# A change to a kernel

A Trainium2 kernel in raw Bass. Each change is traced through the code before it is run; then its result is given, and at the end why.

## The inputs

From the reference program:

~~~python
kernel_name = 'mk_seq_postln_d1_jaxref_r8_65ff3b'
~~~

The reference program's inputs, by name, type and shape:

~~~text
L0_attn_hidden_states: float32 [2, 1024, 128]
L0_attn_Wq: float32 [128, 128]
L0_attn_bq: float32 [128]
L0_attn_Wk: float32 [128, 128]
L0_attn_bk: float32 [128]
L0_attn_Wv: float32 [128, 128]
L0_attn_bv: float32 [128]
L0_ffn_ln1_g: float32 [128]
L0_ffn_ln1_b: float32 [128]
L0_ffn_ln2_g: float32 [128]
L0_ffn_ln2_b: float32 [128]
L0_ffn_wq: float32 [128, 128]
L0_ffn_bq: float32 [128]
L0_ffn_wk: float32 [128, 128]
L0_ffn_bk: float32 [128]
L0_ffn_wv: float32 [128, 128]
L0_ffn_bv: float32 [128]
L0_ffn_wo: float32 [128, 128]
L0_ffn_bo: float32 [128]
L0_ffn_gate_w: float32 [128, 8]
L0_ffn_gate_b: float32 [8]
L0_ffn_w1: float32 [8, 128, 512]
L0_ffn_b1: float32 [8, 512]
L0_ffn_w2: float32 [8, 512, 128]
L0_ffn_b2: float32 [8, 128]
~~~

## The kernel

This version passes the check below. Parts that the changes do not touch are left out, as marked.

~~~python
from contextlib import ExitStack
import numpy as np
import concourse.bass as bass
from concourse import mybir
ALU = mybir.AluOpType
ACT = mybir.ActivationFunctionType
AX_X = mybir.AxisListType.X
F32 = mybir.dt.float32
BF16 = mybir.dt.bfloat16
P = 128
B, SEQ, HS = 2, 1024, 128
H, D = 16, 8
BLK = 64
TT = SEQ // P
G = B * TT
E, F = 8, 512
FC = F // P
PAIRS = H // 2
UNITS = B * PAIRS
SLOTS = G + E
UB = 4
SLOT = 64
MROW = 6 * D
SCALE = float(np.float32(1.0 / np.sqrt(D)))
EPS = 1e-5
HI, MID, LO = (0, 0), (3, 1), (5, 2)
AGAIN = ((0, 1, 0), (0, 2, 0), (0, 4, 3), (1, 3, 0), (1, 5, 0), (1, 4, 1))
def block_col(i):
    return BLK * {0: 0, SEQ // BLK - 1: 1, 1: SEQ // BLK - 1}.get(i, i)
def mm(bank, rows, col, left, right):
    return dict(bank=bank, rows=rows, col=col, left=left, right=right)
ALL, LOW, UPP = (0, P), (0, BLK), (BLK, P)
class Layer:
    pass
def full_layer():
    L = Layer()
# ... lines 37 to 56 left out
def block_layer():
    L = Layer()
# ... lines 59 to 81 left out
    def single(j, col):
        return [mm(0, LOW, col, (block_col(2 * j + 2), BLK), (j * P + BLK, BLK)),
                mm(0, UPP, col, (block_col(2 * j - 1), BLK), (j * P, BLK))]
    def single_v(h, e, j, col):
        q0, q1 = j * P, j * P + BLK
        return [(h, q0 // 512, e, (col, BLK), "upp", block_col(2 * j - 1) // P, q0 % 512),
                (h, q1 // 512, e, (col, BLK), "low", block_col(2 * j + 2) // P, q1 % 512)]
    t1, t6 = block_col(2) // P, block_col(13) // P
    tiles, groups = [], []
    for kind in range(6):
# ... lines 92 to 138 left out
    tiles.append(dict(n=2 * P, mms=mms))
# ... lines 140 to 147 left out
def mark_ends(L):
    flat = [(g, i, m[:2]) for g, gr in enumerate(L.av_groups) for i, m in enumerate(gr["mms"])]
    first, last = {}, {}
    for g, i, key in flat:
        first.setdefault(key, (g, i))
        last[key] = (g, i)
    for g, gr in enumerate(L.av_groups):
        gr["mms"] = [m + (first[m[:2]] == (g, i), last[m[:2]] == (g, i)) for i, m in enumerate(gr["mms"])]
    return L
def unit_acts(L, li):
    S, acts = L.slots, []
    for u in range(UNITS):
        acts += [(u * S + e, 0, "EXP", u, e) for e in range(len(L.exp_tiles))]
        t0 = (u - 1) * S - L.lead
        acts += [(t0 + s, 1, "MAX", u, m) for m, s in enumerate(L.max_slot)]
        acts += [(u * S + s, 2, "AV", u, g) for g, s in enumerate(L.av_slot)]
        acts += [(u * S + L.av_slot[-1], 3, "OE", u, 0)]
        acts += [(t0 + S + L.at["MT"], 4, "MT", u, 0), ((u + 1) * S + L.at["OT"], 5, "OT", u, 0)]
        acts += [((u - 1) * S + L.at["V"], 8, "V", u, 0)]
        acts += [(t0 - L.at["K"], 6, "K", u, 0), (t0 - L.at["Q"], 7, "Q", u, 0)]
    return [(t, p, kind, li, u, k) for t, p, kind, u, k in acts]
QKV_STEPS = [("XT", 0, 0), ("XT", 1, 2)] + [("PJ", t, 3 + t) for t in range(TT)] + \
    [("PART", (0, 0), 8), ("PART", (0, 1), 9), ("PART", (1, 0), 12), ("PART", (0, 2), 13), ("PART", (0, 3), 15),
     ("PART", (1, 1), 16), ("PART", (1, 2), 18), ("PART", (1, 3), 20)]
NORM_STEPS = [("RES", 0, 0), ("SUM", 0, 4), ("ROOT", 0, 6), ("SCALE", 0, 8), ("SUM", 1, 12), ("ROOT", 1, 14),
              ("SCALE", 1, 16), ("AFFINE", 0, 20)]
def between(steps, li, b, t0, pace):
    return [(t0 + pace * t, 9, kind, li, b, k) for kind, k, t in steps]
def plan(layers):
    A, F = layers
    RA, RF = 4, 3
    t_f = UNITS * A.slots * RA + 40
    acts = [(RA * a[0],) + a[1:] for a in unit_acts(A, 0)]
    acts += [(t_f + RF * a[0],) + a[1:] for a in unit_acts(F, 1)]
    acts += between(QKV_STEPS, 0, 1, -34 * RA, 5)
    half = PAIRS * A.slots * RA
    acts += between(NORM_STEPS, 1, 0, half + 20 * RA, 4)
    acts += between(QKV_STEPS, 1, 0, half + 40 * RA, 5)
    acts += between(NORM_STEPS, 1, 1, t_f + 12 * RF, 6)
    acts += between(QKV_STEPS, 1, 1, t_f + 56 * RF, 9)
    acts.sort()
    for kind in ("K", "Q", "MAX", "MT", "EXP", "AV", "OE", "OT", "V"):
        mine = [a[3:] for a in acts if a[2] == kind]
        assert mine == sorted(mine)
    shared, before = {}, None
    for _, _, kind, li, u, k in acts:
        if kind in ("K", "Q", "MT", "OT", "XT", "PJ"):
            shared[kind, li, u, k] = before
            before = (kind, li, u, k)
    parts, start, rounds = [], -10 ** 9, 2
    for L, r, t0 in ((A, RA, 0), (F, RF, t_f)):
        lo, span = t0 + r * L.cut, r * UB * L.slots
        parts.append((start, lo, 0))
        body = [a for a in acts if lo <= a[0] < lo + span]
        for i in range(1, rounds):
            again = [(t + i * span, p, kind, li, u + i * UB, x) for t, p, kind, li, u, x in body]
            assert again == [a for a in acts if lo + i * span <= a[0] < lo + (i + 1) * span]
            first = [a[2:] for a in body if a[2:] in shared][0]
            assert shared[first][0] == shared[again[[a[2:] for a in body].index(first)][2:]][0]
        parts.append((lo, lo + span, rounds))
        start = lo + rounds * span
    parts.append((start, 10 ** 9, 0))
    return [([a[2:] for a in acts if lo <= a[0] < hi], rounds) for lo, hi, rounds in parts], shared
def build(nc, x, Wq, bq, Wk, bk, Wv, bv, ln1_g, ln1_b, ln2_g, ln2_b, fwq, fbq, fwk, fbk, fwv, fbv, fwo, fbo,
          gate_w, gate_b, w1, b1, w2, b2, out):
    LAYERS = [mark_ends(block_layer()), mark_ends(full_layer())]
    PARTS, SHARED = plan(LAYERS)
    with ExitStack() as ctx:
        def sb(name, shape, dt=F32):
            return ctx.enter_context(nc.sbuf_tensor(name, shape, dt))
        def pb(name, shape, dt=F32):
            return ctx.enter_context(nc.psum_tensor(name, shape, dt))
        def sem(name):
            return ctx.enter_context(nc.semaphore(name))
        X = sb("X", [P, G, HS])
        X1 = sb("X1", [P, G, HS])
        CTX = sb("CTX", [P, TT, B, H * D])
        XT = sb("XT", [P, G * P])
        QKV = sb("QKV", [P, G, 2 * HS])
        VST = sb("VST", [P, TT, B, H * D])
        QK = sb("QK", [P, 2, TT, B, H, SLOT], BF16)
        WQKV = sb("WQKV", [P, 3 * HS])
        WF = sb("WF", [P, 3 * HS])
        BIAS = sb("BIAS", [P, 2, 3 * HS])
        WO = sb("WO", [P, HS])
        GW = sb("GW", [P, E])
        ROWS = sb("ROWS", [P, 5, HS])
        GB = sb("GB", [P, E])
        B1R = sb("B1R", [E * FC, P])
        B1T = sb("B1T", [P, E * FC])
        IDF = sb("IDF", [P, P])
        IDB = sb("IDB", [P, P], BF16)
        QT = [sb(f"QT{i}", [P, SEQ], BF16) for i in range(UB)]
        KT = [sb(f"KT{i}", [P, 2, SEQ], BF16) for i in range(UB)]
        VB = [sb(f"VB{i}", [P, 3, TT, 2, 32]) for i in range(2)]
        PR = sb("PR", [P, 13, 512])
        NM = [sb(f"NM{i}", [P, 2 * TT]) for i in range(2)]
        NR = [sb(f"NR{i}", [P, 2 * TT]) for i in range(2)]
        MS = [sb(f"MS{i}", [P, 2, 3, TT], BF16) for i in range(2)]
        MT = [sb(f"MT{i}", [6 * TT, P], BF16) for i in range(2)]
        OS = sb("OS", [P, 512])
        WRAW = OS[:, 0:3 * HS].rearrange("p (i c) -> p i c", i=3)
        RS = sb("RS", [P, 2 * TT])
        ST = sb("ST", [P, G, 6])
        MV = sb("MV", [P, G, 2])
        VE = sb("VE", [P, G])
        SD = sb("SD", [P, G])
        RD = sb("RD", [P, G])
        NMR = sb("NMR", [P, TT])
        LG = sb("LG", [P, G, E])
        LE = sb("LE", [P, G, E])
        LM = sb("LM", [P, G])
        OH = sb("OH", [P, G, E])
        RANK = sb("RANK", [P, E])
        PREF = sb("PREF", [P, G, E])
        CUM = [sb(f"CUM{i}", [P, G, E]) for i in range(2)]
        TOT = sb("TOT", [P, G, E])
        TL = sb("TL", [P, E])
        EN = [sb(f"EN{i}", [P, E]) for i in range(2)]
        S128 = sb("S128", [P, E])
        POSF = sb("POSF", [P, G])
        POS = sb("POS", [P, G], mybir.dt.uint32)
        EJF = sb("EJF", [P, SLOTS])
        EJ = sb("EJ", [P, SLOTS], mybir.dt.int32)
        CMP = sb("CMP", [P, SLOTS, E])
        JC = sb("JC", [P, SLOTS])
        KC = sb("KC", [P, G])
        TRI = sb("TRI", [P, P])
        ONES = sb("ONES", [P, P])
# ... lines 277 to 281 left out
        XSB = free[:, o:o + SLOTS * HS].rearrange("p (s n) -> p s n", n=HS)
        YSB = free[:, o + SLOTS * HS:o + 2 * SLOTS * HS].rearrange("p (s n) -> p s n", n=HS)
        H1 = [PR[:, i, :] for i in range(3)]
        HT = [PR[:, 3 + i, :] for i in range(3)]
        XST = PR[:, 6:6 + SLOTS // 4, :].rearrange("p a b -> p (a b)")
        XC = PR[:, 12, 0:3 * P]
        MOE = CTX[:].rearrange("p t b c -> p (t b) c")
        ZERO = VST[:].rearrange("p t b c -> p (t b) c")
        XS = nc.dram_tensor("sorted_rows", (SLOTS * P, HS), F32).ap()
        YS = nc.dram_tensor("sorted_results", (SLOTS * P, HS), F32).ap()
        HN2 = QKV[:].rearrange("p g c -> p (g c)")[:, 0:G * HS].rearrange("p (g c) -> p g c", g=G)
        PM = [pb(f"PM{i}", [P, 1024]) for i in range(2)]
        PE = [pb(f"PE{i}", [P, 512]) for i in range(2)]
        PO = pb("PO", [P, 512])
        PX = pb("PX", [P, 512])
        PXB = PX[:].bitcast(BF16)
        YB = [PE[0][:, 0:HS], PE[1][:, 0:HS], PM[0][:, 0:HS]]
        TB = [PX, PO, PM[1][:, 512:1024]]
        PMR = [PM[i // 2][:, 512 * (i % 2):512 * (i % 2) + 512] for i in range(4)]
# ... lines 301 to 306 left out
        s_part = sem("s_part"); s_rem = [sem(f"s_rem{b}") for b in range(B)]
        s_parts = [sem(f"s_parts{b}") for b in range(B)]
        s_trans = sem("s_trans"); s_qk = sem("s_qk"); s_k1 = sem("s_k1")
        s_maxmm = sem("s_maxmm"); s_max = sem("s_max"); s_split = sem("s_split")
        s_mt = sem("s_mt"); s_mte = sem("s_mte"); s_mrow = sem("s_mrow")
        s_sc = sem("s_sc"); s_exp = sem("s_exp"); s_v = sem("s_v")
        s_av = sem("s_av"); s_oe = sem("s_oe"); s_ot = sem("s_ot"); s_rs = sem("s_rs"); s_ctx = sem("s_ctx")
        s_dve = sem("s_dve")
        s_var = sem("s_var"); s_std = sem("s_std"); s_stat = sem("s_stat"); s_norm = sem("s_norm")
        s_res = sem("s_res"); s_aff = sem("s_aff")
        s_wo = sem("s_wo"); s_gate = sem("s_gate"); s_oh = sem("s_oh")
        s_count = sem("s_count"); s_pos = sem("s_pos"); s_zero = sem("s_zero"); s_zeroed = sem("s_zeroed")
        s_tri = sem("s_tri"); s_jc = sem("s_jc"); s_we = sem("s_we"); s_scat = sem("s_scat"); s_xs = [sem(f"s_xs{i}") for i in range(SLOTS // 8)]
        s_xc = sem("s_xc"); s_h = sem("s_h"); s_he = sem("s_he"); s_ht = sem("s_ht"); s_hte = sem("s_hte")
        s_y = sem("s_y"); s_ye = sem("s_ye"); s_ys = sem("s_ys"); s_back = sem("s_back")
        s_fin = sem("s_fin")
        NCONST = UB + 3 * TT + E
        NX = [len(L.exp_tiles) for L in LAYERS]
        NMX = [len(L.max_steps) for L in LAYERS]
        NAV = [len(L.av_groups) for L in LAYERS]
        BX = [0, UNITS * NX[0]]
        BM = [0, UNITS * NMX[0]]
        BA = [0, UNITS * NAV[0]]
        BU = [0, UNITS]
        def wait(eng, s, value):
            if not (isinstance(value, int) and value <= 0):
                eng.wait_ge(s, value)
        def run(eng, do):
            for acts, rounds in PARTS:
                if not rounds:
                    for kind, li, u, k in acts:
                        do(kind, li, u, u, k)
                else:
                    with eng.Fori(0, rounds) as r:
                        for kind, li, u, k in acts:
                            do(kind, li, u, r * UB + u, k)
        def part(w, t0, b, place):
            return QK[:, w, t0:t0 + 4, b, :, place * D:(place + 1) * D]
        def rest(q, w):
            return QKV[:, 4 * q:4 * q + 4, w * HS:(w + 1) * HS].rearrange("p t (h d) -> p t h d", d=D)
        PART_ORDER = {0: [(0, 0), (1, 0), (0, 2), (1, 2)]}
        for b_ in (1, 2, 3):
            PART_ORDER[b_] = [k for kind, k, _ in QKV_STEPS if kind == "PART" and k[1] in (0, 2)]
        def part_count(li, b, k):
            return 2 * (4 * (2 * li + b) + PART_ORDER[2 * li + b].index(k) + 1)
        def kt_free(eng, li, u):
            if isinstance(u, int) and u < UB:
                wait(eng, s_sc, BX[li] + (u - UB + 1) * NX[0])
            else:
                eng.wait_ge(s_sc, BX[li] + (u - UB + 1) * NX[li])
        block = ctx.enter_context(nc.Block())
        @block.sync
        def _(sp):
            for b in range(B):
                xb = x[b]
                g = b * TT
                sp.dma_start(X[:, g + 1:g + 7, :], xb[P:7 * P, :].rearrange("(j p) c -> p j c", p=P)).then_inc(s_x[b], 16)
                for t, half, blk in ((0, 0, 0), (0, 1, 15), (7, 0, 14), (7, 1, 1)):
                    sp.dma_start(X[half * BLK:(half + 1) * BLK, g + t, :],
                                 xb[blk * BLK:(blk + 1) * BLK, :]).then_inc(s_x[b], 16)
            for i, w in enumerate((Wq, Wk, Wv)):
                sp.dma_start(WRAW[:, i, :], w[:, :]).then_inc(s_w, 16)
            for i, v in enumerate((bq, bk, bv, fbq, fbk, fbv)):
                sp.dma_start(BIAS[:, i // 3, (i % 3) * HS:(i % 3 + 1) * HS], v.partition_broadcast(P)).then_inc(s_w, 16)
            for i, w in enumerate((fwq, fwk, fwv)):
                sp.dma_start(WF[:, i * HS:(i + 1) * HS], w[:, :]).then_inc(s_small, 16)
            sp.dma_start(WO[:], fwo[:, :]).then_inc(s_small, 16)
            sp.dma_start(GW[:], gate_w[:, :]).then_inc(s_small, 16)
            sp.dma_start(GB[:], gate_b.partition_broadcast(P)).then_inc(s_small, 16)
            for i, v in enumerate((ln1_g, ln1_b, ln2_g, ln2_b, fbo)):
                sp.dma_start(ROWS[:, i, :], v.partition_broadcast(P)).then_inc(s_small, 16)
            sp.dma_start(B1R[:], b1.rearrange("e (c f) -> (e c) f", f=P)).then_inc(s_small, 16)
            sp.wait_ge(s_zero, 1)
            for i in range(SLOTS // 8):
                sp.dma_start(XS[i * 8 * P:(i + 1) * 8 * P, :].rearrange("(s p) n -> p s n", p=P),
                             ZERO[:, 0:8, :]).then_inc(s_zeroed, 16)
            def do(kind, li, u0, u, k):
                if kind == "MT":
                    sp.wait_ge(s_mte, BU[li] + u + 1)
                    for h in range(2):
                        row = h * SLOT + MROW
                        sp.dma_start(QT[u0 % UB][row:row + 3, :].rearrange("s (t q) -> s t q", t=TT),
                                     MT[u0 % 2][h * 3 * TT:(h + 1) * 3 * TT, :]).then_inc(s_mrow, 16)
            run(sp, do)
            sp.wait_ge(s_trans, 4 * UNITS)
            sp.dma_start(W1A, w1.rearrange("e h f -> h e f")).then_inc(s_we, 16)
            sp.dma_start(W2A, w2.rearrange("e (c f) n -> f (e c) n", f=P)).then_inc(s_we, 16)
            sp.dma_start(B2A, b2.rearrange("e n -> (e n)").partition_broadcast(P).rearrange("p (e n) -> p e n", n=HS)
                         ).then_inc(s_we, 16)
            sp.wait_ge(s_scat, 16 * G)
            for i in range(SLOTS // 8):
                sp.dma_start(XSB[:, 8 * i:8 * i + 8, :],
                             XS[i * 8 * P:(i + 1) * 8 * P, :].rearrange("(s p) n -> p s n", p=P)).then_inc(s_xs[i], 16)
            for i in range(SLOTS // 3):
                sp.wait_ge(s_ye, 3 * (i + 1) + 3)
                sp.dma_start(YS[i * 3 * P:(i + 1) * 3 * P, :].rearrange("(s p) n -> p s n", p=P),
                             YSB[:, 3 * i:3 * i + 3, :]).then_inc(s_ys, 16)
            for b in range(B):
                g = b * TT
                sp.wait_ge(s_fin, (b + 1) * TT)
                ob = out[b]
                sp.dma_start(ob[P:7 * P, :].rearrange("(j p) c -> p j c", p=P), X1[:, g + 1:g + 7, :]).then_inc(s_out, 16)
                for t, half, blk in ((0, 0, 0), (0, 1, 15), (7, 0, 14), (7, 1, 1)):
                    sp.dma_start(ob[blk * BLK:(blk + 1) * BLK, :],
                                 X1[half * BLK:(half + 1) * BLK, g + t, :]).then_inc(s_out, 16)
            sp.wait_ge(s_out, 16 * 5 * B)
        @block.gpsimd
        def _(pool):
            nc.gpsimd.memset(IDF[:], 0.0).then_inc(s_rank, 1)
            nc.gpsimd.memset(IDB[:], 0.0).then_inc(s_rank, 1)
            pool.wait_ge(s_rank, 2)
            for t in (IDF, IDB):
                nc.gpsimd.affine_select(out=t[:], in_=t[:], compare_op=ALU.not_equal, fill=1.0, base=0,
                                        pattern=[[-1, P]], channel_multiplier=1).then_inc(s_ident, 1)
            nc.gpsimd.memset(ONES[:], 1.0).then_inc(s_tri, 1)
            nc.gpsimd.memset(TRI[:], 1.0).then_inc(s_tri, 1)
            pool.wait_ge(s_tri, 2)
            nc.gpsimd.affine_select(out=TRI[:], in_=TRI[:], compare_op=ALU.is_gt, fill=0.0, base=0,
                                    pattern=[[1, P]], channel_multiplier=-1).then_inc(s_tri, 1)
            for j in range(SLOTS):
                nc.gpsimd.memset(JC[:, j:j + 1], float(j)).then_inc(s_jc, 1)
            pool.wait_ge(s_jc, SLOTS)
            nc.gpsimd.tensor_scalar(KC[:], JC[:, 0:G], float(P), None, ALU.mult).then_inc(s_jc, 1)
            pool.wait_ge(s_ident, 2)
            n = 0
            for i in range(2):
                for kind, rows in enumerate((ALL, ALL, LOW, UPP)):
                    if kind == 0:
                        nc.gpsimd.memset(VB[i][:], 0.0).then_inc(s_init, 1)
                    else:
                        nc.gpsimd.memset(VB[i][rows[0]:rows[1], kind - 1, :, :, D:D + 1], 1.0).then_inc(s_init, 1)
                    n += 1
                    pool.wait_ge(s_init, n)
            def do(kind, li, u0, u, k):
                L = LAYERS[li]
                if kind == "RES":
                    pool.wait_ge(s_x[u], 16 * 5)
                    pool.wait_ge(s_ctx, 2 * PAIRS * (u + 1))
                    xb = X[:, u * TT:(u + 1) * TT, :]
                    nc.gpsimd.tensor_tensor(xb, xb, CTX[:, :, u, :], ALU.add).then_inc(s_res, 1)
                if kind == "AFFINE":
                    if u == 0:
                        pool.wait_ge(s_small, 16 * 12)
                    pool.wait_ge(s_norm, 2 * TT * (u + 1))
                    xb = X[:, u * TT:(u + 1) * TT, :]
                    nc.gpsimd.tensor_tensor(xb, xb, ROWS[:, 0:1, :].broadcast_to([P, TT, HS]), ALU.mult).then_inc(s_aff, 1)
                    pool.wait_ge(s_aff, u + 1)
                    nc.gpsimd.tensor_tensor(xb, xb, ROWS[:, 1:2, :].broadcast_to([P, TT, HS]), ALU.add).then_inc(s_src, 1)
                if kind == "PART" and k[1] == 1:
                    q = 2 * u + k[0]
                    pool.wait_ge(s_proje, 2 * (G * li + 4 * q + 4))
                    pool.wait_ge(s_part, part_count(li, u, (k[0], 0)))
                    for w in range(2):
                        nc.gpsimd.tensor_tensor(rest(q, w), rest(q, w), part(w, 4 * k[0], u, HI[w]),
                                                ALU.subtract).then_inc(s_rem[u], 1)
                if kind == "V":
                    pool.wait_ge(s_proje, 2 * (G * li + (G if u0 >= L.late["V"] else TT)))
                    wait(pool, s_av, (u - 1) * NAV[li] + BA[li] if not isinstance(u, int) or u >= 2
                         else BA[li] + (u - 1) * NAV[0])
                    src = VST[:].rearrange("p t b c -> p t (b c)")[:, :, bass.ds(u * 2 * D, 2 * D)] \
                        .rearrange("p t (h d) -> p t h d", h=2)
                    pool.nop(nofuse=True)
                    for i, kd in enumerate(L.kinds):
                        lo, hi = {"full": ALL, "low": LOW, "upp": UPP}[kd]
                        nc.gpsimd.tensor_copy(VB[u0 % 2][lo:hi, i, :, :, 0:D], src[lo:hi]).then_inc(s_v, 1)
                        pool.wait_ge(s_v, (3 * UNITS if li else 0) + u * len(L.kinds) + (i + 1))
                        pool.nop(nofuse=True)
                if kind == "MT":
                    a, r, m = NM[u0 % 2], NR[u0 % 2], MS[u0 % 2]
                    a3 = a[:].rearrange("p (h t) -> p h t", h=2)
                    r3 = r[:].rearrange("p (h t) -> p h t", h=2)
                    c = BU[li] * 4 + u * 4
                    pool.wait_ge(s_max, BM[li] + (u + 1) * NMX[li])
                    wait(pool, s_mt, BU[li] + u - 1)
                    pool.nop(nofuse=True)
                    nc.gpsimd.tensor_copy(m[:, :, 0, :], a3).then_inc(s_split, 1)
                    pool.wait_ge(s_split, c + 1)
                    nc.gpsimd.tensor_tensor(r3, a3, m[:, :, 0, :], ALU.subtract).then_inc(s_split, 1)
                    pool.wait_ge(s_split, c + 2)
                    pool.nop(nofuse=True)
                    nc.gpsimd.tensor_copy(m[:, :, 1, :], r3).then_inc(s_split, 1)
                    pool.wait_ge(s_split, c + 3)
                    nc.gpsimd.tensor_tensor(m[:, :, 2, :], r3, m[:, :, 1, :], ALU.subtract).then_inc(s_split, 1)
            run(pool, do)
            pool.wait_ge(s_pos, 1)
            pool.wait_ge(s_zeroed, 16 * (SLOTS // 8))
            for g in range(G):
                pool.indirect_dma_start(out=XS, out_offset=bass.IndirectOffsetOnAxis(ap=POS[:, g:g + 1], axis=0),
                                        in_=HN2[:, g, :], in_offset=None).then_inc(s_scat, 16)
            pool.wait_ge(s_xte, 16 + SLOTS // 4)
            with pool.Fori(0, SLOTS // 3) as r:
                for i in range(3):
                    n = r * 3 + i
                    pool.wait_ge(s_h, n + 1)
                    pool.nop(nofuse=True)
                    nc.gpsimd.tensor_copy(XC[:, i * P:(i + 1) * P], XST[:, bass.ds(n * P, P)]).then_inc(s_xc, 1)
            pool.wait_ge(s_ys, 16 * (SLOTS // 3))
            for g in range(G):
# ... lines 505 to 508 left out
        def _(act):
            act.wait_ge(s_wt, 3)
            nc.scalar.mul(WQKV[:, 0:HS], PX[:, 0:HS], SCALE).then_inc(s_wready, 1)
            nc.scalar.copy(WQKV[:, HS:3 * HS], PX[:, HS:3 * HS]).then_inc(s_wready, 1)
            act.wait_ge(s_w, 16 * 9)
            for i in range(2):
                nc.scalar.mul(BIAS[:, i, 0:HS], BIAS[:, i, 0:HS], SCALE).then_inc(s_bscaled, 1)
            def parts(li, b, half, k):
                q, t0 = 2 * b + half, 4 * half
                if k == 0:
                    act.wait_ge(s_proje, 2 * (G * li + 4 * q + 4))
                else:
                    act.wait_ge(s_rem[b], 4 * li + 2 * half + 2)
                for w in range(2):
                    nc.scalar.copy(part(w, t0, b, (HI, MID)[k // 2][w]), rest(q, w)).then_inc(s_part, 1)
            def transposed(q):
                act.wait_ge(s_xt, q + 1)
                nc.scalar.copy(XT[:, q % 4 * 512:(q % 4 + 1) * 512], (PE[q] if q < 2 else PX)[:]).then_inc(s_xte, 1)
            for q in range(2):
                transposed(q)
            for k in (0, 2):
                for q in range(2):
                    parts(0, 0, q, k)
            act.wait_ge(s_small, 16 * 12)
            nc.scalar.mul(WF[:, 0:HS], WF[:, 0:HS], SCALE).then_inc(s_wready, 1)
            def do(kind, li, u0, u, k):
                L = LAYERS[li]
                if kind == "XT":
                    transposed(4 * li + 2 * u + k)
                if kind == "ROOT":
                    act.wait_ge(s_var, 2 * u + k + 1)
                    nc.scalar.activation(SD[:, 0:TT], VE[:, 0:TT], ACT.Sqrt).then_inc(s_std, 1)
                if kind == "SCALE":
                    act.wait_ge(s_stat, 2 * u + k + 1)
                    src, dst = ((X, X1), (X1, X))[k]
                    for t in range(TT):
                        g = u * TT + t
                        nc.scalar.activation(dst[:, g, :], src[:, g, :], ACT.Identity, bias=NMR[:, t:t + 1],
                                             scale=RD[:, t:t + 1]).then_inc(s_norm, 1)
                if kind == "K":
                    kt_free(act, li, u)
                    act.wait_ge(s_trans, 2 * BU[li] + 2 * u + 1)
                    nc.scalar.copy(KT[u0 % UB][0:SLOT, 0, :], PXB[0:SLOT, :]).then_inc(s_qk, 1)
                if kind == "PART" and k[1] in (0, 2):
                    parts(li, u, *k)
                if kind == "Q":
                    act.wait_ge(s_trans, 2 * BU[li] + 2 * u + 2)
                    nc.scalar.copy(QT[u0 % UB][:], PXB).then_inc(s_qk, 1)
                if kind == "EXP":
                    n = L.exp_tiles[k]["n"]
                    count = BX[li] + u * NX[li] + k
                    act.wait_ge(s_sc, count + 1)
                    e = k - L.ring
                    du = 0
                    while e < 0:
                        e += NX[li]
                        du -= 1
                    g = [i for i, gr in enumerate(L.av_groups) if gr["last"] >= e][0]
                    if li == 1 and isinstance(u, int) and u + du < 0:
                        act.wait_ge(s_av, BA[1] - NAV[0] + [i for i, gr in enumerate(LAYERS[0].av_groups)
                                                            if gr["last"] >= k][0] + 1)
                    elif not isinstance(u, int) or u + du >= 0:
                        act.wait_ge(s_av, BA[li] + (u + du) * NAV[li] + g + 1)
                    nc.scalar.activation(PR[:, k % L.ring, 0:n], PE[(u0 * NX[li] + k) % 2][:, 0:n],
                                         ACT.Exp).then_inc(s_exp, 1)
            run(act, do)
            for n in range(2):
                for q in range(G // 4):
                    act.wait_ge(s_xt, 8 + 4 * n + q + 1)
                    nc.scalar.copy(XT[:, q * 512:(q + 1) * 512], PE[q % 2][:]).then_inc(s_xte, 1)
                if n == 0:
                    act.wait_ge(s_wt, 4)
                    nc.scalar.copy(B1T[:], PX[:, 0:E * FC]).then_inc(s_wready, 1)
                    act.wait_ge(s_var, 5)
                    nc.scalar.activation(SD[:], VE[:], ACT.Sqrt).then_inc(s_std, 1)
            for q in range(SLOTS // 4):
                act.wait_ge(s_xt, 16 + q + 1)
                nc.scalar.copy(XST[:, q * 512:(q + 1) * 512], PE[q % 2][:]).then_inc(s_xte, 1)
            act.nop(nofuse=True).then_inc(s_he, 3)
            with act.Fori(0, SLOTS // 3) as r:
                for i in range(3):
                    n = r * 3 + i
                    act.wait_ge(s_h, n + 4)
                    act.wait_ge(s_ht, n + 1)
                    nc.scalar.copy(H1[i], PMR[i]).then_inc(s_he, 1)
            act.wait_ge(s_var, 6)
            nc.scalar.activation(SD[:], VE[:], ACT.Sqrt).then_inc(s_std, 1)
        @block.vector
        def _(dve):
            chain = [0]
            def link(ins):
                chain[0] += 1
                ins.then_inc(s_dve, 1)
                dve.wait_ge(s_dve, chain[0])
            def step(ins):
                chain[0] += 1
                ins.then_inc(s_dve, 1)
            nc.vector.memset(ZERO, 0.0).then_inc(s_zero, 1)
            for i in range(UB):
# ... lines 608 to 617 left out
            def projected(li, g, ps):
                bias = BIAS[:, li, :]
                b, t = divmod(g, TT)
                dve.wait_ge(s_proj, G * li + g + 1)
                if g % TT == 0 and li == 1:
                    dve.wait_ge(s_v, 3 * PAIRS * (b + 1))
                nc.vector.tensor_tensor(QKV[:, g, :], ps[:, 0:2 * HS], bias[:, 0:2 * HS], ALU.add).then_inc(s_proje, 1)
                nc.vector.tensor_tensor(VST[:, t, b, :], ps[:, 2 * HS:3 * HS], bias[:, 2 * HS:3 * HS],
                                        ALU.add).then_inc(s_proje, 1)
            def last_parts(li, b, half):
                q, t0 = 2 * b + half, 4 * half
                dve.wait_ge(s_rem[b], 4 * li + 2 * half + 2)
                dve.wait_ge(s_part, part_count(li, b, (half, 2)))
                for w in range(2):
                    nc.vector.tensor_tensor(part(w, t0, b, LO[w]), rest(q, w), part(w, t0, b, MID[w]),
                                            ALU.subtract).then_inc(s_parts[b], 1)
                for w, to, of in AGAIN:
                    nc.vector.tensor_copy(part(w, t0, b, to), part(w, t0, b, of)).then_inc(s_parts[b], 1)
            def norm(src, dst, n, fin=None):
                for g in range(G):
                    step(nc.vector.bn_stats(ST[:, g, :], src[:, g, :]))
                dve.wait_ge(s_dve, chain[0])
                for g in range(G):
                    step(nc.vector.bn_aggr(MV[:, g, :], ST[:, g, :]))
                dve.wait_ge(s_dve, chain[0])
                nc.vector.tensor_scalar(VE[:], MV[:, :, 1], EPS, None, ALU.add).then_inc(s_var, 1)
                dve.wait_ge(s_std, n + 2)
                link(nc.vector.reciprocal(RD[:], SD[:]))
                for g in range(G):
                    ins = nc.vector.tensor_scalar(dst[:, g, :], src[:, g, :], MV[:, g, 0:1], RD[:, g:g + 1],
                                                  ALU.subtract, ALU.mult)
                    if fin is None:
                        step(ins)
                    else:
                        ins.then_inc(fin, 1)
                if fin is None:
                    dve.wait_ge(s_dve, chain[0])
            def affine(dst, k):
                link(nc.vector.tensor_tensor(dst, dst, ROWS[:, k:k + 1, :].broadcast_to([P, G, HS]), ALU.mult))
                nc.vector.tensor_tensor(dst, dst, ROWS[:, k + 1:k + 2, :].broadcast_to([P, G, HS]),
                                        ALU.add).then_inc(s_src, 1)
            dve.wait_ge(s_bscaled, 2)
            dve.wait_ge(s_zeroed, 16 * (SLOTS // 8))
            for g in range(TT):
                projected(0, g, PMR[g % 4])
            for q in range(2):
                dve.wait_ge(s_proje, 2 * (4 * q + 4))
                dve.wait_ge(s_part, part_count(0, 0, (q, 0)))
                for w in range(2):
                    nc.vector.tensor_tensor(rest(q, w), rest(q, w), part(w, 4 * q, 0, HI[w]),
                                            ALU.subtract).then_inc(s_rem[0], 1)
            for q in range(2):
                last_parts(0, 0, q)
            def do(kind, li, u0, u, k):
                L = LAYERS[li]
                if kind == "SUM":
                    src, n = (X, X1)[k], 2 * u + k
                    if k == 0:
                        dve.wait_ge(s_res, u + 1)
                    wait(dve, s_norm, TT * n)
                    for t in range(TT):
                        step(nc.vector.bn_stats(ST[:, t, :], src[:, u * TT + t, :]))
                    dve.wait_ge(s_dve, chain[0])
                    for t in range(TT):
                        step(nc.vector.bn_aggr(MV[:, t, :], ST[:, t, :]))
                    dve.wait_ge(s_dve, chain[0])
                    nc.vector.tensor_scalar(VE[:, 0:TT], MV[:, 0:TT, 1], EPS, None, ALU.add).then_inc(s_var, 1)
                if kind == "SCALE":
                    dve.wait_ge(s_std, 2 * u + k + 1)
                    link(nc.vector.reciprocal(RD[:, 0:TT], SD[:, 0:TT]))
                    link(nc.vector.tensor_tensor(NMR[:], MV[:, 0:TT, 0], RD[:, 0:TT], ALU.mult))
                    nc.vector.tensor_scalar(NMR[:], NMR[:], -1.0, None, ALU.mult).then_inc(s_stat, 1)
                if kind == "PJ":
                    projected(li, u * TT + k, PX)
                if kind == "PART" and k[1] == 3:
                    last_parts(li, u, k[0])
                if kind == "K":
                    kt_free(dve, li, u)
                    dve.wait_ge(s_trans, 2 * BU[li] + 2 * u + 1)
                    nc.vector.tensor_copy(KT[u0 % UB][SLOT:P, 1, :], PXB[SLOT:P, :]).then_inc(s_k1, 1)
                if kind == "MAX":
                    st = L.max_steps[k]
                    pm = PM[(u0 * NMX[li] + k) % 2]
                    dve.wait_ge(s_maxmm, BM[li] + u * NMX[li] + k + 1)
                    if k == 0:
# ... lines 703 to 719 left out
                if kind == "OT":
# ... lines 721 to 723 left out
                    wait(dve, s_ctx, 2 * (BU[li] + u))
                    nc.vector.reciprocal(RS[:], PX[:].rearrange("p (c d) -> p c d", d=32)[:, :, D]).then_inc(s_rs, 1)
                    dve.wait_ge(s_rs, BU[li] + u + 1)
                    for h in range(2):
                        o = CTX[:].rearrange("p t b c -> p t (b c)")[:, :, bass.ds((u * 2 + h) * D, D)] \
                            .rearrange("p (a c) d -> p c a d", a=2)
                        nc.vector.tensor_tensor(o, px[:, :, h, :, 0:D],
                                                rs[:, :, h, :].unsqueeze(3).broadcast_to([P, 4, 2, D]),
                                                ALU.mult).then_inc(s_ctx, 1)
            run(dve, do)
            for q in range(G // 4):
# ... lines 735 to 783 left out
            link(nc.vector.tensor_reduce(EJF[:], CMP[:], AX_X, ALU.add))
            nc.vector.tensor_scalar(EJ[:], EJF[:], float(E - 1), None, ALU.min).then_inc(s_pos, 1)
            dve.wait_ge(s_pos, 2)
            link(nc.vector.tensor_tensor(X[:], X[:], X1[:], ALU.add))
# ... lines 788 to 791 left out
            with dve.Fori(0, SLOTS // 3) as r:
                e = [dve.value_load(EJ[0:1, bass.ds(r * 3 + i, 1)], min_val=0, max_val=E - 1) for i in range(3)]
                for i in range(3):
# ... lines 795 to 797 left out
                    for f in range(FC):
                        nc.vector.tensor_scalar(HT[i][:, f * P:(f + 1) * P], TB[i][:, f * P:(f + 1) * P],
                                                B1T[:, bass.ds(e[i] * FC + f, 1)], 0.0,
                                                ALU.add, ALU.max).then_inc(s_hte, 1)
                for i in range(3):
                    n = r * 3 + i
                    dve.wait_ge(s_y, n + 4)
                    nc.vector.tensor_tensor(YSB[:, bass.ds(n, 1), :], YB[i].unsqueeze(1),
                                            B2A[:, bass.ds(e[i], 1), :], ALU.add).then_inc(s_ye, 1)
            dve.wait_ge(s_back, 16 * G)
            link(nc.vector.tensor_tensor(X[:], X[:], MOE, ALU.add))
            norm(X, X1, 4, s_fin)
        @block.tensor
        def _(pe):
            pe.wait_ge(s_ident, 2)
            pe.wait_ge(s_w, 16 * 9)
            for i in range(3):
                pe.transpose(PX[:, i * P:(i + 1) * P], WRAW[:, i, :], IDF[:]).then_inc(s_wt, 1)
            def tile_transposes(q, src, bank):
                for t in range(4):
                    ins = pe.transpose(bank[:, t * P:(t + 1) * P], src(4 * (q % 4) + t), IDF[:])
                ins.then_inc(s_xt, 1)
            def transposes(n, src):
                for q in range(4 * n, 4 * n + 4):
                    if q > 9:
                        pe.wait_ge(s_xte, q - 1)
                    tile_transposes(q, src, PE[q % 2])
            def projection(li, g, bank):
                pe.wait_ge(s_xte, 4 * li + g // 4 + 1)
                pe.matmul(bank[:, 0:3 * HS], XT[:, g * P:(g + 1) * P], (WQKV, WF)[li][:], start=True,
                          stop=True).then_inc(s_proj, 1)
# ... lines 829 to 852 left out
            def do(kind, li, u0, u, k):
                L = LAYERS[li]
# ... lines 855 to 868 left out
                if kind in ("K", "Q"):
                    w = 1 if kind == "K" else 0
                    shared_free(kind, li, u0, u, k)
                    pe.wait_ge(s_parts[0], 16 * (li + 1))
                    if u0 >= L.late["K"]:
                        pe.wait_ge(s_parts[1], 16 * (li + 1))
                    if u0 == 0:
                        pe.wait_ge(s_const, NCONST)
                    for t in range(TT):
                        src = QK[:, w, t, :, :, :].rearrange("p b h s -> p (b h s)")[:, bass.ds(u * P, P)]
                        ins = pe.transpose(PXB[:, t * P:(t + 1) * P], src, IDB[:])
                    ins.then_inc(s_trans, 1)
                if kind == "MAX":
                    st = L.max_steps[k]
# ... lines 883 to 886 left out
                    count = BM[li] + u * NMX[li] + k
                    wait(pe, s_max, count - 1)
                    for item in st["mms"]:
                        h, m = item if isinstance(item, tuple) else (st["h"], item)
                        (r0, r1), (l0, ln), (c0, cn) = m["rows"], m["left"], m["right"]
                        o = m["bank"] * 512 + m["col"]
                        ins = pe.matmul(pm[r0:r1, o:o + cn], q[:, l0:l0 + ln], kt[:, h, c0:c0 + cn],
                                        start=True, stop=True)
                    ins.then_inc(s_maxmm, 1)
                if kind == "EXP":
                    count = BX[li] + u * NX[li] + k
                    if k == 0:
                        pe.wait_ge(s_mrow, 32 * (BU[li] + u + 1))
                    wait(pe, s_exp, count - 1)
                    ps = PE[(u0 * NX[li] + k) % 2]
                    for h, m in L.exp_tiles[k]["mms"]:
                        (r0, r1), (l0, ln), (c0, cn) = m["rows"], m["left"], m["right"]
                        ins = pe.matmul(ps[r0:r1, m["col"]:m["col"] + cn], kt[:, h, l0:l0 + ln], q[:, c0:c0 + cn],
                                        start=True, stop=True)
                    ins.then_inc(s_sc, 1)
                if kind == "AV":
                    gr = L.av_groups[k]
# ... lines 909 to 912 left out
                    for h, half, e, (c0, cn), kd, t, o, first, last in gr["mms"]:
                        r = 64 * h + 32 * half
                        ins = pe.matmul(PO[r:r + 32, o:o + cn], vb[:, L.kinds.index(kd), t, h, :],
                                        PR[:, e % L.ring, c0:c0 + cn], start=first, stop=last,
                                        skip_group_check=True, tile_position=(0, r))
                    ins.then_inc(s_av, 1)
                if kind == "MT":
                    shared_free(kind, li, u0, u, k)
# ... lines 921 to 924 left out
                if kind == "OT":
                    shared_free(kind, li, u0, u, k)
                    pe.wait_ge(s_oe, BU[li] + u + 1)
                    for c in range(4):
                        ins = pe.transpose(PX[:, c * P:(c + 1) * P], OS[:, c * P:(c + 1) * P], IDF[:])
                    ins.then_inc(s_ot, 1)
            run(pe, do)
            pe.wait_ge(s_ctx, 4 * UNITS)
            transposes(2, lambda g: CTX[:, g % TT, g // TT, :])
            pe.wait_ge(s_max, BM[1] + UNITS * NMX[1])
            for g in range(G):
# ... lines 936 to 938 left out
                if g % 4 == 3:
                    ins.then_inc(s_wo, 1)
            pe.transpose(PX[:, 0:E * FC], B1R[:], IDF[0:E * FC, 0:E * FC]).then_inc(s_wt, 1)
            pe.wait_ge(s_src, 3)
            transposes(3, lambda g: HN2[:, g, :])
            for g in range(G):
                pe.wait_ge(s_xte, 12 + g // 4 + 1)
                ins = pe.matmul(PO[:, g * E:(g + 1) * E], XT[:, g * P:(g + 1) * P], GW[:], start=True, stop=True)
            ins.then_inc(s_gate, 1)
            pe.wait_ge(s_oh, 1)
            pe.wait_ge(s_tri, 3)
# ... lines 950 to 952 left out
            for q in range(SLOTS // 4):
                pe.wait_ge(s_xs[q // 2], 16)
                pe.wait_ge(s_xte, 16 + q - 1)
                for t in range(4):
                    ins = pe.transpose(PE[q % 2][:, t * P:(t + 1) * P], XSB[:, 4 * q + t, :], IDF[:])
                ins.then_inc(s_xt, 1)
            pe.wait_ge(s_xte, 16 + SLOTS // 4)
            pe.wait_ge(s_pos, 2)
# ... lines 961 to 964 left out
            with pe.Fori(0, SLOTS // 3) as r:
# ... lines 966 to 974 left out
                for i in range(3):
# ... lines 976 to 978 left out
                    for f in range(FC):
                        ins = pe.transpose(TB[i][:, f * P:(f + 1) * P], H1[i][:, f * P:(f + 1) * P], IDF[:])
                    ins.then_inc(s_ht, 1)
                for i in range(3):
                    n = r * 3 + i
                    pe.wait_ge(s_hte, n * 4 + 16)
                    pe.wait_ge(s_ye, n + 1)
                    for f in range(FC):
                        ins = pe.matmul(YB[i], HT[i][:, f * P:(f + 1) * P],
                                        W2A[:, bass.ds(e[i] * FC + f, 1), :].rearrange("p o n -> p (o n)"),
                                        start=(f == 0), stop=(f == FC - 1))
                    ins.then_inc(s_y, 1)
_INS = ['hidden_states', 'Wq', 'bq', 'Wk', 'bk', 'Wv', 'bv']
_FFN = ['ln1_g', 'ln1_b', 'ln2_g', 'ln2_b', 'wq', 'bq', 'wk', 'bk', 'wv', 'bv', 'wo', 'bo', 'gate_w', 'gate_b',
        'w1', 'b1', 'w2', 'b2']
_NAMES = ['L0_attn_' + n for n in _INS] + ['L0_ffn_' + n for n in _FFN]
def kernel(**inputs):
# ... lines 996 to 1001 left out
    for name in _NAMES:
        a = _np.ascontiguousarray(inputs[name])
        arrays[f"in_{name}_dram"] = a
        args.append(nc.dram_tensor(f"in_{name}_dram", a.shape, _mybir.dt.from_np(a.dtype), kind="ExternalInput").ap())
    args.append(nc.dram_tensor("out_0_dram", (B, SEQ, HS), F32, kind="ExternalOutput").ap())
# ... lines 1007 to 1010 left out
~~~

## The check

Each version is built for the chip and then run in the instruction-level simulator with its race detector on. The run must end, and the outputs must be finite and agree with the reference within bounds. A version can fail by a data race, a semaphore race, a deadlock, NaN or inf, wrong values, a read of memory that it has not written, or a refusal by the build. The simulator fills memory that was never written with NaN and refuses most reads of bytes that still belong to an earlier tile.

## Change 1, to the kernel above

~~~diff
--- before.py
+++ after.py
@@ -167,10 +167,10 @@
         acts += [(t0 - L.at["K"], 6, "K", u, 0), (t0 - L.at["Q"], 7, "Q", u, 0)]
     return [(t, p, kind, li, u, k) for t, p, kind, u, k in acts]
 QKV_STEPS = [("XT", 0, 0), ("XT", 1, 2)] + [("PJ", t, 3 + t) for t in range(TT)] + \
-    [("PART", (0, 0), 8), ("PART", (0, 1), 9), ("PART", (1, 0), 12), ("PART", (0, 2), 13), ("PART", (0, 3), 15),
-     ("PART", (1, 1), 16), ("PART", (1, 2), 18), ("PART", (1, 3), 20)]
-NORM_STEPS = [("RES", 0, 0), ("SUM", 0, 4), ("ROOT", 0, 6), ("SCALE", 0, 8), ("SUM", 1, 12), ("ROOT", 1, 14),
-              ("SCALE", 1, 16), ("AFFINE", 0, 20)]
+    [("PART", (0, 0), 8), ("PART", (0, 1), 9), ("PART", (1, 0), 12), ("PART", (0, 2), 12), ("LO", (0, 0), 14),
+     ("LO", (0, 1), 15), ("PART", (1, 1), 13), ("PART", (1, 2), 16), ("LO", (1, 0), 18), ("LO", (1, 1), 19)]
+NORM_STEPS = [("RES", 0, 0)] + [("SUM", (0, i), 3 + i) for i in range(TT // 2)] + [("ROOT", 0, 7), ("SCALE", 0, 8)] + \
+    [("SUM", (1, i), 11 + i) for i in range(TT // 2)] + [("ROOT", 1, 15), ("SCALE", 1, 16), ("AFFINE", 0, 17)]
 def between(steps, li, b, t0, pace):
     return [(t0 + pace * t, 9, kind, li, b, k) for kind, k, t in steps]
 def plan(layers):
@@ -253,7 +253,7 @@
         VE = sb("VE", [P, G])
         SD = sb("SD", [P, G])
         RD = sb("RD", [P, G])
-        NMR = sb("NMR", [P, TT])
+        NR2 = sb("NR2", [P, G])
         LG = sb("LG", [P, G, E])
         LE = sb("LE", [P, G, E])
         LM = sb("LM", [P, G])
@@ -313,7 +313,7 @@
         s_av = sem("s_av"); s_oe = sem("s_oe"); s_ot = sem("s_ot"); s_rs = sem("s_rs"); s_ctx = sem("s_ctx")
         s_dve = sem("s_dve")
         s_var = sem("s_var"); s_std = sem("s_std"); s_stat = sem("s_stat"); s_norm = sem("s_norm")
-        s_res = sem("s_res"); s_aff = sem("s_aff")
+        s_res = sem("s_res"); s_newton = sem("s_newton"); s_ln = sem("s_ln"); s_aff = sem("s_aff")
         s_wo = sem("s_wo"); s_gate = sem("s_gate"); s_oh = sem("s_oh")
         s_count = sem("s_count"); s_pos = sem("s_pos"); s_zero = sem("s_zero"); s_zeroed = sem("s_zeroed")
         s_tri = sem("s_tri"); s_jc = sem("s_jc"); s_we = sem("s_we"); s_scat = sem("s_scat"); s_xs = [sem(f"s_xs{i}") for i in range(SLOTS // 8)]
@@ -349,6 +349,13 @@
             PART_ORDER[b_] = [k for kind, k, _ in QKV_STEPS if kind == "PART" and k[1] in (0, 2)]
         def part_count(li, b, k):
             return 2 * (4 * (2 * li + b) + PART_ORDER[2 * li + b].index(k) + 1)
+        def root_step(eng, ops, s, before, v, y, t):
+            for i, ins in enumerate((lambda: ops.tensor_tensor(t, y, y, ALU.mult),
+                                     lambda: ops.tensor_tensor(t, t, v, ALU.mult),
+                                     lambda: ops.tensor_scalar(t, t, -0.5, 1.5, ALU.mult, ALU.add),
+                                     lambda: ops.tensor_tensor(y, y, t, ALU.mult))):
+                ins().then_inc(s, 1)
+                eng.wait_ge(s, before + i + 1)
         def kt_free(eng, li, u):
             if isinstance(u, int) and u < UB:
                 wait(eng, s_sc, BX[li] + (u - UB + 1) * NX[0])
@@ -444,6 +451,14 @@
                     pool.wait_ge(s_ctx, 2 * PAIRS * (u + 1))
                     xb = X[:, u * TT:(u + 1) * TT, :]
                     nc.gpsimd.tensor_tensor(xb, xb, CTX[:, :, u, :], ALU.add).then_inc(s_res, 1)
+                if kind == "SCALE":
+                    n, src, dst = 2 * u + k, (X, X1)[k], (X1, X)[k]
+                    pool.wait_ge(s_std, n + 1)
+                    root_step(pool, nc.gpsimd, s_newton, 4 * n, VE[:, 0:TT], RD[:, 0:TT], NR2[:, 0:TT])
+                    for t in range(TT):
+                        g = u * TT + t
+                        nc.gpsimd.tensor_scalar(dst[:, g, :], src[:, g, :], MV[:, t, 0:1], RD[:, t:t + 1],
+                                                ALU.subtract, ALU.mult).then_inc(s_norm, 1)
                 if kind == "AFFINE":
                     if u == 0:
                         pool.wait_ge(s_small, 16 * 12)
@@ -524,6 +539,11 @@
             def transposed(q):
                 act.wait_ge(s_xt, q + 1)
                 nc.scalar.copy(XT[:, q % 4 * 512:(q % 4 + 1) * 512], (PE[q] if q < 2 else PX)[:]).then_inc(s_xte, 1)
+            def root(n, count):
+                act.wait_ge(s_var, n + 1)
+                nc.scalar.activation(SD[:, 0:count], VE[:, 0:count], ACT.Ln).then_inc(s_ln, 1)
+                act.wait_ge(s_ln, n + 1)
+                nc.scalar.activation(RD[:, 0:count], SD[:, 0:count], ACT.Exp, scale=-0.5).then_inc(s_std, 1)
             for q in range(2):
                 transposed(q)
             for k in (0, 2):
@@ -536,15 +556,7 @@
                 if kind == "XT":
                     transposed(4 * li + 2 * u + k)
                 if kind == "ROOT":
-                    act.wait_ge(s_var, 2 * u + k + 1)
-                    nc.scalar.activation(SD[:, 0:TT], VE[:, 0:TT], ACT.Sqrt).then_inc(s_std, 1)
-                if kind == "SCALE":
-                    act.wait_ge(s_stat, 2 * u + k + 1)
-                    src, dst = ((X, X1), (X1, X))[k]
-                    for t in range(TT):
-                        g = u * TT + t
-                        nc.scalar.activation(dst[:, g, :], src[:, g, :], ACT.Identity, bias=NMR[:, t:t + 1],
-                                             scale=RD[:, t:t + 1]).then_inc(s_norm, 1)
+                    root(2 * u + k, TT)
                 if kind == "K":
                     kt_free(act, li, u)
                     act.wait_ge(s_trans, 2 * BU[li] + 2 * u + 1)
@@ -579,8 +591,7 @@
                 if n == 0:
                     act.wait_ge(s_wt, 4)
                     nc.scalar.copy(B1T[:], PX[:, 0:E * FC]).then_inc(s_wready, 1)
-                    act.wait_ge(s_var, 5)
-                    nc.scalar.activation(SD[:], VE[:], ACT.Sqrt).then_inc(s_std, 1)
+                    root(4, G)
             for q in range(SLOTS // 4):
                 act.wait_ge(s_xt, 16 + q + 1)
                 nc.scalar.copy(XST[:, q * 512:(q + 1) * 512], PE[q % 2][:]).then_inc(s_xte, 1)
@@ -591,8 +602,7 @@
                     act.wait_ge(s_h, n + 4)
                     act.wait_ge(s_ht, n + 1)
                     nc.scalar.copy(H1[i], PMR[i]).then_inc(s_he, 1)
-            act.wait_ge(s_var, 6)
-            nc.scalar.activation(SD[:], VE[:], ACT.Sqrt).then_inc(s_std, 1)
+            root(5, G)
         @block.vector
         def _(dve):
             chain = [0]
@@ -624,14 +634,13 @@
                 nc.vector.tensor_tensor(QKV[:, g, :], ps[:, 0:2 * HS], bias[:, 0:2 * HS], ALU.add).then_inc(s_proje, 1)
                 nc.vector.tensor_tensor(VST[:, t, b, :], ps[:, 2 * HS:3 * HS], bias[:, 2 * HS:3 * HS],
                                         ALU.add).then_inc(s_proje, 1)
-            def last_parts(li, b, half):
+            def last_parts(li, b, half, w):
                 q, t0 = 2 * b + half, 4 * half
                 dve.wait_ge(s_rem[b], 4 * li + 2 * half + 2)
                 dve.wait_ge(s_part, part_count(li, b, (half, 2)))
-                for w in range(2):
-                    nc.vector.tensor_tensor(part(w, t0, b, LO[w]), rest(q, w), part(w, t0, b, MID[w]),
-                                            ALU.subtract).then_inc(s_parts[b], 1)
-                for w, to, of in AGAIN:
+                nc.vector.tensor_tensor(part(w, t0, b, LO[w]), rest(q, w), part(w, t0, b, MID[w]),
+                                        ALU.subtract).then_inc(s_parts[b], 1)
+                for to, of in [a[1:] for a in AGAIN if a[0] == w]:
                     nc.vector.tensor_copy(part(w, t0, b, to), part(w, t0, b, of)).then_inc(s_parts[b], 1)
             def norm(src, dst, n, fin=None):
                 for g in range(G):
@@ -642,7 +651,8 @@
                 dve.wait_ge(s_dve, chain[0])
                 nc.vector.tensor_scalar(VE[:], MV[:, :, 1], EPS, None, ALU.add).then_inc(s_var, 1)
                 dve.wait_ge(s_std, n + 2)
-                link(nc.vector.reciprocal(RD[:], SD[:]))
+                root_step(dve, nc.vector, s_dve, chain[0], VE[:], RD[:], NR2[:])
+                chain[0] += 4
                 for g in range(G):
                     ins = nc.vector.tensor_scalar(dst[:, g, :], src[:, g, :], MV[:, g, 0:1], RD[:, g:g + 1],
                                                   ALU.subtract, ALU.mult)
@@ -667,30 +677,28 @@
                     nc.vector.tensor_tensor(rest(q, w), rest(q, w), part(w, 4 * q, 0, HI[w]),
                                             ALU.subtract).then_inc(s_rem[0], 1)
             for q in range(2):
-                last_parts(0, 0, q)
+                for w in range(2):
+                    last_parts(0, 0, q, w)
             def do(kind, li, u0, u, k):
                 L = LAYERS[li]
                 if kind == "SUM":
-                    src, n = (X, X1)[k], 2 * u + k
-                    if k == 0:
+                    src, n = (X, X1)[k[0]], 2 * u + k[0]
+                    if k[0] == 0:
                         dve.wait_ge(s_res, u + 1)
                     wait(dve, s_norm, TT * n)
-                    for t in range(TT):
+                    tiles = (2 * k[1], 2 * k[1] + 1)
+                    for t in tiles:
                         step(nc.vector.bn_stats(ST[:, t, :], src[:, u * TT + t, :]))
                     dve.wait_ge(s_dve, chain[0])
-                    for t in range(TT):
+                    for t in tiles:
                         step(nc.vector.bn_aggr(MV[:, t, :], ST[:, t, :]))
-                    dve.wait_ge(s_dve, chain[0])
-                    nc.vector.tensor_scalar(VE[:, 0:TT], MV[:, 0:TT, 1], EPS, None, ALU.add).then_inc(s_var, 1)
-                if kind == "SCALE":
-                    dve.wait_ge(s_std, 2 * u + k + 1)
-                    link(nc.vector.reciprocal(RD[:, 0:TT], SD[:, 0:TT]))
-                    link(nc.vector.tensor_tensor(NMR[:], MV[:, 0:TT, 0], RD[:, 0:TT], ALU.mult))
-                    nc.vector.tensor_scalar(NMR[:], NMR[:], -1.0, None, ALU.mult).then_inc(s_stat, 1)
+                    if tiles[1] == TT - 1:
+                        dve.wait_ge(s_dve, chain[0])
+                        nc.vector.tensor_scalar(VE[:, 0:TT], MV[:, 0:TT, 1], EPS, None, ALU.add).then_inc(s_var, 1)
                 if kind == "PJ":
                     projected(li, u * TT + k, PX)
-                if kind == "PART" and k[1] == 3:
-                    last_parts(li, u, k[0])
+                if kind == "LO":
+                    last_parts(li, u, *k)
                 if kind == "K":
                     kt_free(dve, li, u)
                     dve.wait_ge(s_trans, 2 * BU[li] + 2 * u + 1)
~~~

### Trace

1. The hunks, in diff order.
 - `QKV_STEPS`: `("PART", (0, 2), 13)` becomes 12, the `k[1] == 3` parts become four `LO` steps at 14, 15, 18, 19, and `(1, 1)` and `(1, 2)` move to 13 and 16. It touches QK, QKV, `s_part`, `s_rem`, `s_parts`.
 - `NORM_STEPS`: `SUM` splits into four tile pairs per pass; `ROOT` moves to 7 and 15, `AFFINE` to 17.
 - NMR `[P, TT]` becomes NR2 `[P, G]`: 32 bytes more per partition.
 - Semaphores `s_newton` and `s_ln` are added; `s_stat` loses its users.
 - `root_step`: four dependent ops on VE, RD, NR2.
 - gpsimd gains `SCALE` (X, X1, MV, RD, `s_norm`).
 - ScalarE: `root` replaces Sqrt by Ln and Exp (VE, SD, RD, `s_ln`, `s_std`); its `SCALE` is removed.
 - VectorE: `last_parts` takes one `w`; `norm` uses `root_step`; `SUM` takes pairs; its `SCALE` is removed; `LO` is dispatched.

2. Plan order. `between` gives `(t0 + pace * t, 9, kind, li, b, k)`, and `acts.sort()` sorts the whole tuple. `PART (1, 0)` and `PART (0, 2)` now both have t = 12. For li=0, b=1: t0 = -34*4 = -136, pace 5, so both have time -136 + 60 = -76. Priority 9, kind, li and b are equal, so k decides, and (0, 2) < (1, 0). ScalarE's program order is therefore (0,0), (0,2), (1,0), (1,2). The `QKV_STEPS` list itself still says (0,0), (1,0), (0,2), (1,2).

3. Does `part_count` follow the sorted order or the list order? The line is `PART_ORDER[b_] = [k for kind, k, _ in QKV_STEPS if kind == "PART" and k[1] in (0, 2)]`: list order. So index((1,0)) = 1 and index((0,2)) = 2. For li=0, b=1 the base is 4*(2*0+1) = 4, giving part_count(0,1,(0,0)) = 10, (1,0) = 12, (0,2) = 14, (1,2) = 16.
 Actual increments, two per part starting from the 8 of b=0: (0,0) brings `s_part` to 10, (0,2) to 12, (1,0) to 14, (1,2) to 16. The values for (1,0) and (0,2) are swapped.

4. Who waits on 12? gpsimd at `PART (1, 1)`: `pool.wait_ge(s_proje, 2 * (G * li + 4 * q + 4))` with q = 3, i.e. 32, then `pool.wait_ge(s_part, part_count(li, u, (k[0], 0)))` = 12. That is met when ScalarE finishes the MID copies of half 0. Next gpsimd runs `rest(q, w) - part(w, 4, 1, HI[w])` into `rest(q, w)` with q = 3.
 The half-1 HI copies, `nc.scalar.copy(part(w, t0, b, ...), rest(q, w))` with k=0, are issued after the one that brought the count to 12.
 Does anything else order them? The s_proje wait concerns VectorE's writes of QKV. The earlier gpsimd step, `PART (0, 1)`, is for half 0. ScalarE's `(1, 0)` waits only on `s_proje`. No edge leads from the (1,0) copies to gpsimd's read, nor the other way.
 So ScalarE writes QK places HI of tiles 4..7, b=1, while gpsimd reads them, and ScalarE reads `rest(3, w)` while gpsimd overwrites it in place. Both pairs are unordered. The engines run in parallel and synchronise only through semaphores, as the Trainium skill's architecture page states.

5. Could another wait rescue it by accident? On ScalarE the order is (0,2), then (1,0), back to back except for tied or intervening acts; gpsimd's `(1,1)` follows at 13. Its waits are exhausted by the two quoted above. Time in the plan is only emission order per engine, not synchronisation. The same tie exists for li=1, b=0 (pace 5) and li=1, b=1 (pace 9). For li=0, b=0 the preamble loop `for k in (0, 2): for q in range(2)` matches `PART_ORDER[0]`, so that block is clean. The first exposed instance is b=1 of layer 0, emitted ahead of the main body.

6. VectorE's `LO (0, *)` waits for part_count((0,2)) = 14, which comes after both (0,2) and (1,0): late but safe. `LO (1, *)` waits for 16: right. Each `last_parts` call now makes 1 + 3 increments, so four calls per batch give 16, agreeing with `16 * (li + 1)`. The AGAIN copies read places 0, 3, 1, none of which is the LO just written (5 or 2), so nothing is read in flight.

7. Could a deadlock precede the race? ScalarE's (0,2) waits `s_rem` for 4*li + 2, supplied by gpsimd's `PART (0, 1)` at 9, which waits only for `s_part` 10. That closes. (1,2) at 16 waits 4*li + 4, supplied by `(1, 1)` at 13. No cycle.
 Do the asserts in `plan` still hold? The new steps lie within the old 0..20 span, XT and PJ times are unchanged, so `shared` is unchanged too; the hidden layer constants do not have to be known for that. A loop window spanning four units is far longer than the gaps between the old steps, which already had to stay outside it.

8. Norm. `SUM` for n waits `s_norm` >= 8n, before it rewrites ST, MV and VE. The second pair's chain wait covers earlier `bn_aggr`s, as `chain[0]` counts all. `VE` increments `s_var`; `root(n, TT)` waits n+1, and Ln to Exp is ordered by `s_ln`. gpsimd waits `s_std` n+1, then Newton waits 4n+1 .. 4n+4. RD is rewritten by ScalarE only after the next `s_var`, which follows the eight `s_norm` increments. That closes RD, VE and MV reuse. X1 written by gpsimd is read again by it only through `s_norm`, SUM, `s_var`, `s_std`: ordered.

9. Legality and the tail. gpsimd operands are all in SBUF; MV and RD are `[P, 1]` scalars. `root_step` in `norm` uses `s_dve` from `chain[0]`, then `chain[0] += 4`: consistent. `norm` with n = 4 waits `s_std` 6, supplied by `root(5, G)` after the four ROOTs and `root(4, G)`. NR2 is written by the first op before it is read.

10. Weighing. The norm rewrite holds. The tie at 12 makes the wait value for half 1's HI name the half-0 MID copies, so gpsimd touches QK and QKV with no ordering against ScalarE, on every schedule as far as edges go. Wrong remainders could also follow, but the detector meets the unordered pair first, during the build-up of batch 1 in layer 0. The forecast is a data race.

Verdict before the run: it fails with a data race (chance of passing: 4 in 100).

### Result

The version failed with a data race.

~~~text
RaceCondition: Single-core race (core 0)
READ(QK) without proper synchronization with prior op WRITE(QK) which is Activation instruction #24, but this READ is only synchronized with Activation instructions through #23.
Prior Instruction I-1352 : ACT TensorCopy wait:S[s_proje]>=32 out=[dt.bfloat16@QK_set+9216:[[32768, 128], [2048, 4], [64, 16], [1, 8]]] in=[dt.float32@QKV_set+3072:[[4096, 128], [256, 4], [1, 128]]]  update:S[s_part]++1
Current Instruction I-294 :  PL TensorTensor wait:S[s_part]>=12 out=[dt.float32@QKV_set+3072:[[4096, 128], [256, 4], [1, 128]]] in=[dt.float32@QKV_set+3072:[[4096, 128], [256, 4], [1, 128]], dt.bfloat16@QK_set+9216:[[32768, 128], [2048, 4], [64, 16], [1, 8]]] op=AluOpType.subtract  update:S[s_rem1]++1
~~~

## Trying a fix

Steps 2 to 4 found it: the message's `S[s_part]>=12` on Pool I-294 is `PART (1, 1)`, and ACT I-1352 is the HI copy of `PART (1, 0)`, ending at 14. Listing `(0, 2)` first makes `PART_ORDER` follow the sort in all three projection blocks.

~~~diff
--- before.py
+++ after.py
@@ -168,5 +168,5 @@
     return [(t, p, kind, li, u, k) for t, p, kind, u, k in acts]
 QKV_STEPS = [("XT", 0, 0), ("XT", 1, 2)] + [("PJ", t, 3 + t) for t in range(TT)] + \
-    [("PART", (0, 0), 8), ("PART", (0, 1), 9), ("PART", (1, 0), 12), ("PART", (0, 2), 12), ("LO", (0, 0), 14),
+    [("PART", (0, 0), 8), ("PART", (0, 1), 9), ("PART", (0, 2), 12), ("PART", (1, 0), 12), ("LO", (0, 0), 14),
      ("LO", (0, 1), 15), ("PART", (1, 1), 13), ("PART", (1, 2), 16), ("LO", (1, 0), 18), ("LO", (1, 1), 19)]
 NORM_STEPS = [("RES", 0, 0)] + [("SUM", (0, i), 3 + i) for i in range(TT // 2)] + [("ROOT", 0, 7), ("SCALE", 0, 8)] + \
~~~

For batch 1 of layer 0, `PART (1, 1)` now waits for 14, after both HI copies of half 1, and `LO (0, *)` waits for 12, after both MID copies of half 0. Emission order is unchanged, so no new cycle arises and no space is added. The remaining risk is a fault hidden behind this one, in the Newton norm or in left-out lines; the norm's printed waits close, so a pass is likely. Chance of passing: 86 in 100.

The patched version passed the check.

The run confirms that the listed order now gives gpsimd the wait it needs; the patched version was not run on a chip. It cures the fault, and the added wait is order the remainders need. It gives up nothing of the change. The tie at 12 stays, and `PART_ORDER` still takes list order, so building it from the sorted steps would guard later edits. The hunk was the only edit, so its effect was tested alone. ACT I-1352 itself is the w = 0 copy, which brings `s_part` to 13; the w = 1 copy of `PART (1, 0)` brings it to 14. Unchanged emission order alone does not rule out a cycle, as the wait of `PART (1, 1)` rose from 12 to 14; the copies that reach 14 wait only on `s_proje` and on the earlier `PART (0, 1)`, and the run ended.

## Why change 1 failed

The rule comes from the code: a count taken from `PART_ORDER` names the end of a step only where that step has the same place in the list as in ScalarE's emission order. In the planned blocks `acts.sort()` sets that order by comparing whole tuples, so k decides between two parts of one block at one time. Before the change, times 12 and 13 kept the two orders alike.

A chip could be harmed: the Trainium skill's architecture page has engines ordered only by semaphores. gpsimd could subtract stale HI values, or overwrite `rest(q, w)` in place before ScalarE copies it (neither was run on a chip).

The trace in hindsight. The forecast was right, and by the reported pair: steps 2 to 4 led to it. One detail of step 7 is false: gpsimd's `PART (0, 1)` does not wait only for `s_part` 10, since the code also has it wait on `s_proje` (24 for layer 0, b=1). VectorE's projections supply that count, so the finding of no cycle stands. Step 7's claim that the asserts in `plan` hold leaned on left-out layer constants; the build reaching the race detector settles it for the failing version. The patched version keeps the norm rewrite and the `LO` split, and its pass bears out steps 8 and 9 and the counts and places of step 6 in the simulator. The late wait of step 6 is gone from it, although the two times still tie. The in-place overwrite of step 4 is not named by the message; the new wait orders it too. The ties for layer 1 in step 5 were not reported by the failing run, and the same edit makes the counts agree there.

To carry over. When step times that feed a sorted schedule are changed, look for steps that now tie or change places, work out the sorted order by hand, then compare it with any list that semaphore counts are indexed from.
